# A change to a kernel

A Trainium2 kernel in raw Bass. Each change is traced through the code before it is run; then its result is given, and at the end why.

## The inputs

From the reference program:

~~~python
kernel_name = 'mk_gnn_resnorm_d1_gnn_r32_19520d'
_drawn_inputs = setup_inputs
def setup_inputs(seed: int=0):
    np.random.seed(seed)
    _w = jnp.asarray
    def _rec_inputs():
        import jax
        import jax.numpy as jnp
        _gk = jax.random.key(seed)
        x = -0.0008691 + 1 * jax.random.normal(jax.random.fold_in(_gk, 1), (3125, 64), jnp.float32)
        _s = jax.random.randint(jax.random.fold_in(_gk, 2), (25000,), 0, 3125, jnp.int32)
        _d = jax.random.randint(jax.random.fold_in(_gk, 3), (25000,), 0, 3125, jnp.int32)
        _loop = jnp.arange(3125, dtype=jnp.int32)
        src = jnp.concatenate([_s, _d, _loop])
        dst = jnp.concatenate([_d, _s, _loop])
        _o = jnp.argsort(dst, stable=True)
        src = src[_o]
        dst = dst[_o]
        edge_attr_8 = -0.000153872 + 1.00011 * jax.random.normal(jax.random.fold_in(_gk, 12), (53125, 8), jnp.float32)
        return (x, src, dst, edge_attr_8)
    x, src, dst, edge_attr_8 = _rec_inputs()
    def _L0_gnn_setup():
        import jax, jax.numpy as jnp
        import numpy as np
        N_NODES = 625
        N_EDGES = 31250
        C = 64
        H = 64
        N_BASIS = 8
        key = jax.random.key(seed)
        ks = jax.random.split(key, 10)
        def glorot(k, shape):
            fan_in, fan_out = (shape[0], shape[1])
            lim = np.sqrt(6.0 / (fan_in + fan_out)).astype(np.float32)
            return jax.random.uniform(k, shape, jnp.float32, -lim, lim)
        return {'p': jax.random.normal(ks[0], (N_NODES, C), jnp.float32), 'idx_i': jax.random.randint(ks[1], (N_EDGES,), 0, N_NODES), 'idx_j': jax.random.randint(ks[2], (N_EDGES,), 0, N_NODES), 'basis': jax.random.normal(ks[3], (N_EDGES, N_BASIS), jnp.float32), 'pp_W': glorot(ks[4], (C, C)), 'pp_b': jnp.zeros((C,), jnp.float32), 'pi_W1': glorot(ks[5], (2 * C, H)), 'pi_b1': jnp.zeros((H,), jnp.float32), 'pi_W2': glorot(ks[6], (H, H * N_BASIS)), 'ii_W': glorot(ks[7], (H, C)), 'ii_b': jnp.zeros((C,), jnp.float32)}
    _L0_gnn_all = _L0_gnn_setup()
    _L0_gnn_in = {k: v for k, v in _L0_gnn_all.items() if k in ('pp_W', 'pp_b', 'pi_W1', 'pi_b1', 'pi_W2', 'ii_W', 'ii_b')}
    del _L0_gnn_all
    return {'x': x, 'src': src, 'dst': dst, 'edge_attr_8': edge_attr_8, 'L0_gnn_pp_W': _L0_gnn_in['pp_W'], 'L0_gnn_pp_b': _L0_gnn_in['pp_b'], 'L0_gnn_pi_W1': _L0_gnn_in['pi_W1'], 'L0_gnn_pi_b1': _L0_gnn_in['pi_b1'], 'L0_gnn_pi_W2': _L0_gnn_in['pi_W2'], 'L0_gnn_ii_W': _L0_gnn_in['ii_W'], 'L0_gnn_ii_b': _L0_gnn_in['ii_b']}
def setup_inputs(seed=0):
    import zlib
    import numpy as np
    out = dict(_drawn_inputs(seed))
    spreads = {'L0_gnn_pp_b': (0.0, 0.1), 'L0_gnn_pi_b1': (0.0, 0.1), 'L0_gnn_ii_b': (0.0, 0.1)}
    factors = {}
    for name, (base, spread) in spreads.items():
        noise = np.random.default_rng([zlib.crc32(name.encode()), seed]).standard_normal(out[name].shape)
        drawn = base * np.exp(spread * noise) if base else spread * noise
        out[name] = jnp.asarray(drawn.astype(out[name].dtype))
    for name, factor in factors.items():
        out[name] = (out[name] * factor).astype(out[name].dtype)
    return out
~~~

## The kernel

This version passes the check below. Parts that the changes do not touch are left out, as marked.

~~~python
import concourse.bass as bass
from concourse import mybir
from contextlib import ExitStack
F32 = mybir.dt.float32
F16 = mybir.dt.float16
BF16 = mybir.dt.bfloat16
I32 = mybir.dt.int32
U32 = mybir.dt.uint32
ALU = mybir.AluOpType
ACT = mybir.ActivationFunctionType
AX = mybir.AxisListType
def gnn_residual_norm_kernel(nc, x, src, dst, basis, pp_w, pp_b, pi_w1, pi_b1, pi_w2, ii_w, ii_b, out):
    P = 128
    N, C = x.shape
    E = src.shape[0]
    NB = basis.shape[1]
    H = ii_w.shape[0]
    TG = 4
    DVE_TILE = 1
    TA = TG - 1
    TP = 2 * TG
    EP = P * TP
    PAIRS = -(-E // EP)
    GROUPS = 2 * PAIRS
    TILES = GROUPS * TG
    LAST = E - (PAIRS - 1) * EP
    LFULL, LREST = LAST // TP, LAST % TP
    assert PAIRS >= 4 and LFULL and LREST and C == H == 64
    HALF = (N + 1) // 2 + 1
    REST = N - HALF
    SB_COLS = HALF // 4
    assert HALF % 4 == 0 and SB_COLS <= 512
    BLK = -(-HALF // P)
    FULL = HALF // BLK
    HTAIL = (HALF - FULL * BLK, REST - FULL * BLK)
    USED = FULL + 1
    assert all(0 < n < BLK for n in HTAIL) and 96 <= FULL < P
    TABLE_CHUNKS = ((0, 8), (8, BLK))
    assert max(HTAIL) <= 8 and REST // BLK == FULL
    SPRAY = FULL // 16 * 16
    CHUNKS = [(lo, min(lo + 4, BLK)) for lo in range(0, BLK, 4)]
    b_parts_table = nc.dram_tensor("b_parts_table", (N + P, 2 * H), F16, kind="Internal").ap()
    a_table = nc.dram_tensor("a_table", (N, H), F32, kind="Internal").ap()
    b_table = nc.dram_tensor("b_table", (N + 1, H), F32, kind="Internal").ap()
    beyond_table = nc.dram_tensor("beyond_table", (PAIRS * EP,), F16, kind="Internal").ap()
    ctx = ExitStack()
    with ctx:
        def sb(name, shape, dt=F32):
            return ctx.enter_context(nc.sbuf_tensor(name, shape, dt))
        def sem(name):
            return ctx.enter_context(nc.semaphore(name))
        bank = [ctx.enter_context(nc.psum_tensor(f"bank{i}", [P, 512], F32)) for i in range(8)]
# ... lines 53 to 55 left out
        BASE = 256
        WIN = TG * P // 2
        index = sb("index", [P, 3, TILES], I32)
# ... lines 59 to 61 left out
        basis_sb = sb("basis_sb", [P, TILES, NB])
        x_sb = sb("x_sb", [P, 2, BLK, C])
# ... lines 64 to 68 left out
        iib_row = sb("iib_row", [P, C])
        iiw_sb = sb("iiw_sb", [H, C])
        ident = sb("ident", [P, P])
        node_i = sb("node_i", [P, HALF], I32)
        node_row = sb("node_row", [P, HALF], F16)
# ... lines 74 to 76 left out
        ab_sb = sb("ab_sb", [P, 2, 2, BLK, H])
# ... lines 78 to 82 left out
        src_f = sb("src_f", [P, TILES])
        upper = sb("upper", [P, TILES])
        valid = sb("valid", [P, TILES])
        dst_f = sb("dst_f", [P, TILES])
        base_row = sb("base_row", [1, PAIRS])
        beyond = sb("beyond", [P, TILES], F16)
# ... lines 89 to 92 left out
        flags = sb("flags", [1, GROUPS], I32)
        ones = sb("ones", [P, P])
        b_parts = sb("b_parts", [P, 2, BLK, 2, H], F16)
        place = sb("place", [P, TILES, 3])
# ... lines 97 to 106 left out
        prod = sb("prod", [P, 2, TG, NB + 1, C])
# ... lines 108 to 115 left out
        x_sum = sb("x_sum", [P, 2, BLK])
        xc = sb("xc", [P, 2, BLK, C])
        centre = sb("centre", [P, P])
        mean_of = sb("mean_of", [P, P])
        var = sb("var", [P, 2, BLK])
        std = sb("std", [P, 2, BLK])
        rstd = sb("rstd", [P, 2, BLK])
        eps = sb("eps", [P, 1])
        root_eps = sb("root_eps", [P, 1])
        s_index = sem("s_index")
        s_basis = sem("s_basis")
        s_iib = sem("s_iib")
        s_x = sem("s_x")
# ... lines 129 to 134 left out
        s_iota = sem("s_iota")
# ... lines 136 to 138 left out
        s_xc = sem("s_xc")
        s_p1 = sem("s_p1")
        s_th = sem("s_th")
        s_a_ps = sem("s_a_ps")
        s_b_ps = sem("s_b_ps")
        s_a = sem("s_a")
        s_b = sem("s_b")
        s_w2t = sem("s_w2t")
        s_w2c = sem("s_w2c")
        s_v = sem("s_v")
        s_vc = sem("s_vc")
        s_a_table = sem("s_a_table")
        s_b_table = sem("s_b_table")
        s_b_parts = sem("s_b_parts")
        s_b_parts_table = sem("s_b_parts_table")
        s_zeros = sem("s_zeros")
        s_edge_i = sem("s_edge_i")
        s_base = sem("s_base")
        s_beyond = sem("s_beyond")
        s_beyond_table = sem("s_beyond_table")
        s_outside = sem("s_outside")
        s_flags = sem("s_flags")
        extra = sem("extra")
# ... lines 162 to 165 left out
        windowed = sem("windowed")
# ... lines 167 to 188 left out
        s_centre = sem("s_centre")
# ... lines 190 to 194 left out
        stored = sem("stored")
        block = ctx.enter_context(nc.Block())
        def by_partition(t):
            return [t[h * HALF:h * HALF + FULL * BLK, :].rearrange("(p j) c -> p j c", j=BLK) for h in range(2)]
        def last_nodes(t, h):
            lo = h * HALF + FULL * BLK
            return t[lo:lo + HTAIL[h], :].rearrange("(o j) c -> o j c", o=1)
        first_x = x[0:USED * BLK, :].rearrange("(p j) c -> p j c", j=BLK)
        second_x = by_partition(x)[1]
        def write_table(eng, table, rows_of, h, ready, done):
            for lo, hi in TABLE_CHUNKS:
                eng.wait_ge(ready, (hi + 3) // 4)
                eng.dma_start(by_partition(table)[h][:, lo:hi, :], rows_of[0:FULL, h, lo:hi, :]).then_inc(done, 16)
                if lo == 0:
                    eng.dma_start(last_nodes(table, h), rows_of[FULL:USED, h, 0:HTAIL[h], :]).then_inc(done, 16)
        N_TABLE = 16 * 2 * (len(TABLE_CHUNKS) + 1)
        b_parts_rows = b_parts[:, :, :, :, :].rearrange("p h j a k -> p h j (a k)")
        @block.sync
        def _(sp):
            sp.dma_start(x_sb[0:SPRAY, 0, :, :], first_x[0:SPRAY, :, :]).then_inc(s_x, 16)
            sp.dma_start(x_sb[0:SPRAY, 1, :, :], second_x[0:SPRAY, :, :]).then_inc(s_x, 16)
            sp.dma_start(x_sb[SPRAY:USED, 0, :, :], first_x[SPRAY:USED, :, :]).then_inc(s_x, 16)
            sp.wait_ge(s_pre, 1)
            whole = (PAIRS - 1) * EP
            for i, v in ((2, dst), (0, src)):
                sp.dma_start(index[:, i, 0:TILES - TP].rearrange("p (q t) -> p q t", t=TP),
                             v[0:whole].rearrange("(q p t) -> p q t", p=P, t=TP)).then_inc(s_index, 16)
                sp.dma_start(index[0:LFULL, i, TILES - TP:TILES],
                             v[whole:E - LREST].rearrange("(p t) -> p t", t=TP)).then_inc(s_index, 16)
                sp.dma_start(index[LFULL:LFULL + 1, i, TILES - TP:TILES - TP + LREST],
                             v[E - LREST:E].rearrange("(p t) -> p t", p=1)).then_inc(s_index, 16)
            def load_beyond(i):
                sp.dma_start(win_beyond[:, :], beyond_table[bass.ds(i * EP, EP)].rearrange("(o e) -> o e", o=1).to_broadcast([P, EP])
                             ).then_inc(win_beyond_loaded, 16)
            def load_rows(i):
                first = sp.value_load(index[0:1, 2, bass.ds(TP * i, 1)], min_val=0, max_val=N - 1)
                sp.dma_start(win_rows[:, :, :].rearrange("p a k -> p (a k)"), b_parts_table[bass.ds(first, P), :]
                             ).then_inc(win_rows_loaded, 16)
            sp.wait_ge(s_beyond, 1)
            table = beyond_table.rearrange("(q p t) -> p q t", p=P, t=TP)
            by_pair = beyond[:, :].rearrange("p (q t) -> p q t", t=TP)
            sp.dma_start(table[:, 0:2, :], by_pair[:, 0:2, :]).then_inc(s_beyond_table, 16)
            sp.dma_start(table[:, 2:PAIRS, :], by_pair[:, 2:PAIRS, :]).then_inc(s_beyond_table, 16)
            write_table(sp, a_table, ab_sb[:, 0], 0, s_a, s_a_table)
            sp.wait_ge(s_beyond_table, 32)
            load_beyond(0)
            for h in range(2):
                write_table(sp, b_parts_table, b_parts_rows, h, s_b_parts, s_b_parts_table)
            sp.wait_ge(s_zeros, 1)
            sp.dma_start(b_parts_table[N:N + P, :], zeros[:, 0:2 * H].bitcast(F16)).then_inc(s_b_parts_table, 16)
            sp.dma_start(b_table[N:N + 1, :], zeros[0:1, 0:2 * H].bitcast(F32)).then_inc(s_b_table, 16)
            sp.dma_start(basis_sb[:, 0:TILES - TP, :].rearrange("p (q t) b -> p q (t b)", t=TP),
                         basis[0:whole, :].rearrange("(q p t) b -> p q (t b)", p=P, t=TP)).then_inc(s_basis, 16)
            sp.dma_start(basis_sb[0:LFULL, TILES - TP:TILES, :],
                         basis[whole:E - LREST, :].rearrange("(p t) b -> p t b", t=TP)).then_inc(s_basis, 16)
            sp.dma_start(basis_sb[LFULL:LFULL + 1, TILES - TP:TILES - TP + LREST, :],
                         basis[E - LREST:E, :].rearrange("(p t) b -> p t b", p=1)).then_inc(s_basis, 16)
            sp.wait_ge(s_index, 16 * 6)
            sp.wait_ge(s_b_parts_table, N_TABLE + 16)
            load_rows(0)
            write_table(sp, b_table, ab_sb[:, 1], 0, s_b, s_b_table)
            def load_window(i):
                sp.wait_ge(win_hot_ready, i)
                load_beyond(i)
                sp.wait_ge(windowed, 2 * i)
                load_rows(i)
            with sp.Fori(1, PAIRS) as i:
                load_window(i)
            for q, (lo, hi) in enumerate(CHUNKS):
                sp.wait_ge(normed, q + 1)
                for h, whole in enumerate(by_partition(out)):
                    sp.dma_start(whole[:, lo:hi, :], y[0:FULL, h, lo:hi, :]).then_inc(stored, 16)
                    if lo == 0:
                        sp.dma_start(last_nodes(out, h), y[FULL:USED, h, 0:HTAIL[h], :]).then_inc(stored, 16)
            sp.wait_ge(stored, 16 * (2 * len(CHUNKS) + 2))
        @block.gpsimd
        def _(pool):
            pool.memset(w_diag[:, :, :], 0.0)
            pool.memset(w1_diag[:, :, :, :], 0.0).then_inc(s_wclear, 1)
# ... lines 274 to 281 left out
            def fetch(slot, i, done, **how):
                for t in range(TG):
                    pool.indirect_dma_start(
                        rows[:, slot, t, :], None, (a_table, b_table)[i][:, :],
                        bass.IndirectOffsetOnAxis(stage[:, slot, i, t:t + 1].bitcast(U32), 0), **how
                    ).then_inc(done, 16)
            def gather(g, pair, slot, first):
                pool.wait_ge(staged, g + 1)
                if not first:
                    pool.wait_ge(h_added, g - 1)
                pool.sem_inc(pool_turns, 1)
                fetch(slot, 0, gathered[slot])
                outside_here = pool.value_load(flags[0:1, bass.ds(g, 1)], min_val=0, max_val=P * TG)
                with pool.If(outside_here > 0):
                    pool.wait_ge(gathered[slot], TG * 16 * (pair + 1))
                    pool.sem_inc(pool_turns, 1)
                    fetch(slot, 1, extra, compute_op=ALU.add)
                    pool.reg_add(extra_due, extra_due, TG * 16)
                    pool.wait_ge(extra, extra_due)
                pool.sem_inc(rows_whole, 1)
# ... lines 302 to 316 left out
            pool.reg_mov(extra_due, 0)
            pool.wait_ge(s_flags, 1)
            pool.wait_ge(s_a_table, N_TABLE)
            pool.wait_ge(s_b_table, N_TABLE + 16)
            gather(0, 0, 0, True)
            gather(1, 0, 1, True)
            gather(2, 1, 0, False)
# ... lines 324 to 336 left out
        def _(dve):
            v = nc.vector
            step = [0]
            def chain(inst):
                step[0] += 1
                inst.then_inc(s_dve, 1)
                dve.wait_ge(s_dve, step[0])
            v.memset(index[:, :, TILES - TP:TILES], 0)
            v.memset(basis_sb[:, TILES - TP:TILES, :], 0.0).then_inc(s_pre, 1)
            v.memset(zeros[:, :], 0.0).then_inc(s_zeros, 1)
            v.memset(ones[:, :], 1.0)
            v.memset(eps[:, :], 1e-5)
            v.memset(agg[:, HALF:USED * BLK], 0.0)
            dve.wait_ge(s_x, 16 * 6)
            for lo, hi in CHUNKS:
                v.tensor_copy(x_pairs[0:USED, lo:hi, :, :].rearrange("p j h c -> p h j c"), x_sb[0:USED, :, lo:hi, :]).then_inc(s_pairs, 1)
            dve.wait_ge(s_ident, 2)
            v.tensor_copy(ident16[:, :], ident[:, :])
            dve.wait_ge(s_index, 16 * 6)
            v.tensor_copy(base_row[:, :], index[0:1, 2, 0:TILES:TP]).then_inc(s_base, 1)
            chain(v.tensor_copy(dst_f[:, :], index[:, 2, :]))
            for b, (lo, hi) in enumerate(CHUNKS):
                dve.wait_ge(s_xt, b + 1)
                v.tensor_copy(x_turned[:, lo * USED:hi * USED], bank[b][:, 0:(hi - lo) * USED]).then_inc(s_xc, 1)
            dve.wait_ge(s_edge_i, 2)
            v.tensor_scalar(valid[:, :], edge_i[:, :], float(E), None, ALU.is_lt)
            v.tensor_tensor(beyond[:, :].rearrange("p (q t) -> p q t", t=TP),
                                  dst_f[:, :].rearrange("p (q t) -> p q t", t=TP),
                                  bank[3][:, BASE:BASE + PAIRS].unsqueeze(2).to_broadcast([P, PAIRS, TP]), ALU.subtract
                                  ).then_inc(s_beyond, 1)
# ... lines 367 to 374 left out
            v.tensor_reduce(outside_n[:, :], outside[:, :].rearrange("p (g t) -> p g t", t=TG), axis=AX.X,
                            op=ALU.add).then_inc(s_outside, 1)
            chain(v.tensor_tensor(from_n[:, :], from_n[:, :], inside[:, :], ALU.mult))
            chain(v.tensor_tensor(index[:, 1, :], from_n[:, :], dst_f[:, :], ALU.add))
            def stage_index(g, slot):
                v.tensor_copy(stage[:, slot, :, :], index[:, 0:2, bass.ds(TG * g, TG)]).then_inc(staged, 1)
            stage_index(0, 0)
            stage_index(1, 1)
            def window_one_hot(i, first):
                dve.wait_ge(win_beyond_loaded, 16 * (i + 1))
                if not first:
                    dve.wait_ge(windowed, 2 * i)
                v.tensor_scalar(win_hot[:, :, :].rearrange("n p t -> n (p t)"), win_beyond[:, :], lane[:, 0:1], None,
                                ALU.is_equal).then_inc(win_hot_ready, 1)
            dve.wait_ge(s_w1, 16 * 3)
            for q, (lo, hi) in enumerate(CHUNKS):
                dve.wait_ge(s_a_ps, q + 1)
                v.tensor_tensor(ab_sb[0:USED, 0, :, lo:hi, :],
                                bank[q][0:USED, 0:(hi - lo) * P].rearrange("p (j h c) -> p h j c", h=2, c=H),
                                b1_row[0:USED, :, :].unsqueeze(2).to_broadcast([USED, 2, hi - lo, H]), ALU.add).then_inc(s_a, 1)
            window_one_hot(0, True)
            v.tensor_copy(flags[:, :], bank[3][0:1, BASE:BASE + GROUPS]).then_inc(s_flags, 1)
            for q, (lo, hi) in enumerate(CHUNKS):
                dve.wait_ge(s_b, q + 1)
                v.tensor_tensor(b_parts[0:USED, :, lo:hi, 1, :], ab_sb[0:USED, 1, :, lo:hi, :], b_parts[0:USED, :, lo:hi, 0, :],
                                ALU.subtract).then_inc(s_b_parts, 1)
            dve.wait_ge(s_w2t, 1)
            v.tensor_copy(w2_turned[:, :, :, :],
                          bank[4][0:H, :].rearrange("j (b k) -> j b k", k=H).unsqueeze(2).to_broadcast([H, NB, 2, H])
                          ).then_inc(s_w2c, 1)
            dve.wait_ge(s_v, 1)
            chain(v.tensor_copy(v_f[:, :], bank[5][:, :]))
            chain(v.tensor_copy(v_parts[:, 0, :], v_f[:, :]))
            v.tensor_tensor(v_parts[:, 1, :], v_f[:, :], v_parts[:, 0, :], ALU.subtract).then_inc(s_vc, 1)
            dve.wait_ge(s_iota, 1)
            v.tensor_copy(node_row[:, :], node_i[:, :])
            chain(v.tensor_copy(src_f[:, :], index[:, 0, :]))
            chain(v.tensor_scalar(upper[:, :], src_f[:, :], float(HALF), None, ALU.is_ge))
            v.scalar_tensor_tensor(out=place[:, :, 0], in0=upper[:, :], scalar=-float(HALF), in1=src_f[:, :],
                                   op0=ALU.mult, op1=ALU.add)
            chain(v.tensor_tensor(place[:, :, 2], upper[:, :], valid[:, :], ALU.mult))
            chain(v.tensor_tensor(place[:, :, 1], valid[:, :], place[:, :, 2], ALU.subtract))
            chain(v.memset(mean_of[:, :], 0.0))
            for h in range(2):
                last = v.memset(mean_of[64 * h:64 * h + 64, C * h:C * h + C], 1.0 / C)
            chain(last)
            v.tensor_tensor(centre[:, :], ident[:, :], mean_of[:, :], ALU.subtract).then_inc(s_centre, 1)
            chain(v.tensor_reduce(x_sum[0:USED, :, :], x_sb[0:USED, :, :, :], axis=AX.X, op=ALU.add))
            chain(v.scalar_tensor_tensor(out=xc[0:USED, :, :, :].rearrange("p h j c -> p (h j) c"),
                                         in0=x_sum[0:USED, :, :].rearrange("p h j -> p (h j)").unsqueeze(2).to_broadcast([USED, 2 * BLK, C]),
                                         scalar=-1.0 / C, in1=x_sb[0:USED, :, :, :].rearrange("p h j c -> p (h j) c"),
                                         op0=ALU.mult, op1=ALU.add))
            chain(v.tensor_scalar(xc[0:USED, :, :, :], xc[0:USED, :, :, :], 2.0, None, ALU.mult))
            dve.wait_ge(s_basis, 16 * 3)
            dve.wait_ge(s_iib, 16)
            chain(v.tensor_copy(prod[:, :, :, NB, :].rearrange("p s t c -> p (s t) c"),
                                iib_row[:, :].unsqueeze(1).to_broadcast([P, 2 * TG, C])))
            def take_h(g, pair, slot, stage_next):
                dve.wait_ge(gathered[slot], TG * 16 * (pair + 1))
                dve.wait_ge(rows_whole, g + 1)
                if stage_next:
                    stage_index(g + 2, slot)
                dve.wait_ge(windowed, g + 1)
                v.tensor_tensor(h_sb[:, slot, :, :], rows[:, slot, :, :],
                                turn_ps[slot][:, WIN:WIN + TG * H].rearrange("p (t k) -> p t k", k=H),
                                ALU.add).then_inc(h_added, 1)
                v.tensor_copy(basis_g[:, slot, :, :], basis_sb[:, bass.ds(TG * g, TG), :])
                dve.wait_ge(h_added, g + 1)
                v.tensor_copy(h_parts[:, slot, :, 0, :], h_sb[:, slot, :, :]).then_inc(h_high, 1)
                dve.wait_ge(h_high, g + 1)
                v.tensor_tensor(h_parts[:, slot, :, 1, :], h_sb[:, slot, :, :], h_parts[:, slot, :, 0, :],
                                ALU.subtract).then_inc(h_ready, 1)
            def products(g, slot):
                dve.wait_ge(hv_ready, TG * g + DVE_TILE + 1)
                v.tensor_tensor(prod[:, slot, DVE_TILE, 0:NB, :],
                                hv_ps[DVE_TILE % 2][:, :].rearrange("p (b c) -> p b c", c=C),
                                basis_g[:, slot, DVE_TILE, :].unsqueeze(2).to_broadcast([P, NB, C]),
                                ALU.mult).then_inc(dve_products, 1)
            def sum_products(g, slot):
                dve.wait_ge(act_products, TA * (g + 1))
                dve.wait_ge(dve_products, g + 1)
                v.tensor_reduce(z_sb[:, slot, :, :], prod[:, slot, :, :, :].rearrange("p t b c -> p t c b"),
                                axis=AX.X, op=ALU.add).then_inc(z_ready, 1)
            def one_hots(g, slot, first):
                if not first:
                    dve.wait_ge(parts_ready, g - 1)
                v.tensor_copy(place_g[:, slot, :, :], place[:, bass.ds(TG * g, TG), :]).then_inc(placed, 1)
                dve.wait_ge(placed, g + 1)
                if not first:
                    dve.wait_ge(scattered, TG * (g - 1))
                for t in range(TG):
                    v.tensor_scalar(onehot[:, slot, t, :], node_row[:, :], place_g[:, slot, t, 0:1], None,
                                    ALU.is_equal).then_inc(onehot_ready, 1)
            def group(g, pair, slot, first, more=True):
                take_h(g, pair, slot, more)
                if slot == 1 and more:
                    window_one_hot(pair + 1, False)
                sum_products(g - 1, 1 - slot)
                products(g, slot)
                one_hots(g - 1, 1 - slot, first)
            take_h(0, 0, 0, True)
            products(0, 0)
            for g in (1, 2, 3):
                group(g, g // 2, g % 2, g < 3)
            with dve.Fori(2, PAIRS - 1) as i:
                for slot in range(2):
                    group(2 * i + slot, i, slot, False)
            for g in (GROUPS - 2, GROUPS - 1):
                group(g, PAIRS - 1, g % 2, False, more=False)
            sum_products(GROUPS - 1, 1)
            one_hots(GROUPS - 1, 1, False)
            for b in (0, 2):
                dve.wait_ge(sums_done, b + 1)
                v.tensor_copy(agg[:, b * SB_COLS:(b + 1) * SB_COLS], sums_ps[b][:, 0:SB_COLS]).then_inc(agg_ready, 1)
            for q, (lo, hi) in enumerate(CHUNKS):
# ... lines 490 to 504 left out
        def _(act):
            a = nc.scalar
            act.dma_start(x_sb[SPRAY:FULL, 1, :, :], second_x[SPRAY:FULL, :, :]).then_inc(s_x, 16)
            act.dma_start(x_sb[FULL:USED, 1, 0:HTAIL[1], :], last_nodes(x, 1)).then_inc(s_x, 16)
            act.dma_start(x_sb[FULL:USED, 1, HTAIL[1]:BLK, :], x[0:BLK - HTAIL[1], :].rearrange("(o j) c -> o j c", o=1)).then_inc(s_x, 16)
            act.wait_ge(s_wclear, 1)
            for h in range(2):
                part = slice(64 * h, 64 * h + 64)
                act.dma_start(w_diag[part, h, :], pp_w[:, :]).then_inc(s_w, 16)
                act.dma_start(ppb_col[part, :], pp_b.rearrange("(p o) -> p o", o=1)).then_inc(s_w, 16)
            for h in range(2):
# ... lines 516 to 525 left out
            for q, (lo, hi) in enumerate(CHUNKS):
                act.wait_ge(s_b_ps, q + 1)
                b_ps = bank[4 + q][0:USED, 0:(hi - lo) * P].rearrange("p (j h c) -> p h j c", h=2, c=H)
                a.activation(ab_sb[0:USED, 1, :, lo:hi, :], b_ps, ACT.Copy)
                a.activation(b_parts[0:USED, :, lo:hi, 0, :], b_ps, ACT.Copy).then_inc(s_b, 1)
            write_table(act, b_table, ab_sb[:, 1], 1, s_b, s_b_table)
            act.dma_start(iib_row[:, :], ii_b.rearrange("(o c) -> o c", o=1).to_broadcast([P, C])).then_inc(s_iib, 16)
            def copy_h(g, slot):
                act.wait_ge(h_transposed, g + 1)
                a.activation(h_turned[:, slot, :, :], turn_ps[slot][:, 0:TG * P // 2].bitcast(F16).rearrange("p (t e) -> p t e", e=P),
                             ACT.Copy).then_inc(h_copied, 1)
            def products(g, slot, t):
                act.wait_ge(hv_ready, TG * g + t + 1)
                for b in range(NB):
                    last = a.activation(prod[:, slot, t, b, :], hv_ps[t % 2][:, b * C:(b + 1) * C], ACT.Copy,
                                        scale=basis_g[:, slot, t, b:b + 1])
                last.then_inc(act_products, 1)
            def messages(g, slot, first):
                act.wait_ge(z_ready, g + 1)
                if not first:
                    act.wait_ge(parts_ready, g - 1)
                a.activation(msg[:, slot, :, :], z_sb[:, slot, :, :], ACT.Tanh)
                a.activation(split[:, slot, :, 0, :], z_sb[:, slot, :, :], ACT.Tanh).then_inc(activated, 1)
            def group(g, slot, first_messages, back=True):
                copy_h(g, slot)
                for t in range(TG):
                    if t != DVE_TILE:
                        products(g, slot, t)
                    if t == 0 and back:
                        messages(g - 1, 1 - slot, first_messages)
# ... lines 556 to 574 left out
        def _(pe):
            m = nc.tensor
            pe.wait_ge(s_ident, 2)
            for j in range(BLK):
                if j % 4 == 0:
                    pe.wait_ge(s_pairs, j // 4 + 1)
                last = m.transpose(bank[j // 4][:, (j % 4) * USED:(j % 4 + 1) * USED],
                                   x_pairs[0:USED, j, :, :].rearrange("p h c -> p (h c)"), ident[0:USED, 0:USED])
                if j == BLK - 1:
                    pe.wait_ge(s_base, 1)
                    last = m.matmul(bank[3][:, BASE:BASE + PAIRS], ones[0:1, :], base_row[:, :], start=True, stop=True)
                if j % 4 == 3 or j == BLK - 1:
                    last.then_inc(s_xt, 1)
            pe.wait_ge(s_w, 16 * 4)
            for b, (lo, hi) in enumerate(CHUNKS):
                pe.wait_ge(s_xc, b + 1)
                m.matmul(bank[4 + b][:, 0:(hi - lo) * USED], w_diag[:, :, :].rearrange("p h c -> p (h c)"),
                         x_turned[:, lo * USED:hi * USED], start=True, stop=True).then_inc(s_p1, 1)
            pe.wait_ge(s_w1, 16 * 3)
            for i, ready in enumerate((s_a_ps, s_b_ps)):
                for j in range(BLK):
                    pe.wait_ge(s_th, j // 4 + 1 if i == 0 else len(CHUNKS))
                    if i == 0 and j == BLK - 1:
                        pe.wait_ge(s_outside, 1)
# ... lines 599 to 622 left out
            def transpose_h(g, slot):
                pe.wait_ge(h_ready, g + 1)
                for t in range(TG):
                    last = m.transpose(turn_ps[slot][:, t * P // 2:(t + 1) * P // 2].bitcast(F16),
                                       h_parts[:, slot, t, :, :].rearrange("p a k -> p (a k)"), ident16[:, :])
                last.then_inc(h_transposed, 1)
# ... lines 629 to 654 left out
            def window_rows(g, pair, slot):
                pe.wait_ge(win_hot_ready, pair + 1)
                pe.wait_ge(win_rows_loaded, 16 * (pair + 1))
                for t in range(TG):
                    for part in range(2):
                        last = m.matmul(turn_ps[slot][:, WIN + t * H:WIN + (t + 1) * H], win_hot[:, :, TG * slot + t],
                                        win_rows[:, part, :], start=(part == 0), stop=(part == 1))
                last.then_inc(windowed, 1)
            def group(g, pair, slot, first=False, back=True, more=True):
                transpose_h(g, slot)
                for t in range(TG):
                    if back and t != 1:
                        scatter_tile(g - 2, slot, max(t - 1, 0))
                    times_v(g, slot, t, first)
                    if t == 1 and more:
                        window_rows(g + 1, pair + slot, 1 - slot)
                if back:
                    scatter_tile(g - 2, slot, TG - 1)
# ... lines 673 to 692 left out
_INS = ['x', 'src', 'dst', 'edge_attr_8', 'L0_gnn_pp_W', 'L0_gnn_pp_b', 'L0_gnn_pi_W1', 'L0_gnn_pi_b1',
        'L0_gnn_pi_W2', 'L0_gnn_ii_W', 'L0_gnn_ii_b']
def kernel(**inputs):
# ... lines 696 to 701 left out
    for name in _INS:
        a = _np.ascontiguousarray(inputs[name])
        arrays[f"in_{name}_dram"] = a
        args.append(nc.dram_tensor(f"in_{name}_dram", a.shape, _mybir.dt.from_np(a.dtype), kind="ExternalInput").ap())
    shape = inputs['x'].shape
    args.append(nc.dram_tensor("out_0_dram", tuple(shape), _mybir.dt.float32, kind="ExternalOutput").ap())
# ... lines 708 to 711 left out
~~~

## The check

Each version is built for the chip and then run in the instruction-level simulator with its race detector on. The run must end, and the outputs must be finite and agree with the reference within bounds. A version can fail by a data race, a semaphore race, a deadlock, NaN or inf, wrong values, a read of memory that it has not written, or a refusal by the build. The simulator fills memory that was never written with NaN and refuses most reads of bytes that still belong to an earlier tile. The race detector takes semaphore waits and drains, with what follows from them, as order. Queue order serves between TensorE's matmuls and transposes, except in the row-tile case below; on another engine it does not order a compute instruction's write after an earlier compute instruction's read, whatever the distance. It also counts as data races, when nothing orders them, two engines on one PSUM bank and 32-partition quadrant, reads included; two matmuls from different row tiles of one tiling mode into one bank and quadrant; and two Pool instructions in which different Q7 cores both read or both write the same 16 partitions, the cores being counted from each operand's start partition. A wait on an engine's compute instruction covers its earlier compute instructions. Most reads of SBUF or PSUM bytes last written under another tensor's name are refused, padding included.

## Change 1, to the kernel above

~~~diff
--- before.py
+++ after.py
@@ -24,6 +24,7 @@
     GROUPS = 2 * PAIRS
     TILES = GROUPS * TG
     LAST = E - (PAIRS - 1) * EP
+    EARLY = 2
     LFULL, LREST = LAST // TP, LAST % TP
     assert PAIRS >= 4 and LFULL and LREST and C == H == 64
     HALF = (N + 1) // 2 + 1
@@ -122,7 +123,9 @@
         rstd = sb("rstd", [P, 2, BLK])
         eps = sb("eps", [P, 1])
         root_eps = sb("root_eps", [P, 1])
-        s_index = sem("s_index")
+        s_dst = sem("s_dst")
+        s_src = sem("s_src")
+        s_first_basis = sem("s_first_basis")
         s_basis = sem("s_basis")
         s_iib = sem("s_iib")
         s_x = sem("s_x")
@@ -142,6 +145,7 @@
         s_a_ps = sem("s_a_ps")
         s_b_ps = sem("s_b_ps")
         s_a = sem("s_a")
+        s_b_high = sem("s_b_high")
         s_b = sem("s_b")
         s_w2t = sem("s_w2t")
         s_w2c = sem("s_w2c")
@@ -154,7 +158,10 @@
         s_zeros = sem("s_zeros")
         s_edge_i = sem("s_edge_i")
         s_base = sem("s_base")
+        s_base_ps = sem("s_base_ps")
+        s_eps = sem("s_eps")
         s_beyond = sem("s_beyond")
+        s_first_beyond = sem("s_first_beyond")
         s_beyond_table = sem("s_beyond_table")
         s_outside = sem("s_outside")
         s_flags = sem("s_flags")
@@ -216,13 +223,16 @@
             sp.dma_start(x_sb[SPRAY:USED, 0, :, :], first_x[SPRAY:USED, :, :]).then_inc(s_x, 16)
             sp.wait_ge(s_pre, 1)
             whole = (PAIRS - 1) * EP
-            for i, v in ((2, dst), (0, src)):
+            for i, v, done in ((2, dst, s_dst), (0, src, s_src)):
                 sp.dma_start(index[:, i, 0:TILES - TP].rearrange("p (q t) -> p q t", t=TP),
-                             v[0:whole].rearrange("(q p t) -> p q t", p=P, t=TP)).then_inc(s_index, 16)
+                             v[0:whole].rearrange("(q p t) -> p q t", p=P, t=TP)).then_inc(done, 16)
                 sp.dma_start(index[0:LFULL, i, TILES - TP:TILES],
-                             v[whole:E - LREST].rearrange("(p t) -> p t", t=TP)).then_inc(s_index, 16)
+                             v[whole:E - LREST].rearrange("(p t) -> p t", t=TP)).then_inc(done, 16)
                 sp.dma_start(index[LFULL:LFULL + 1, i, TILES - TP:TILES - TP + LREST],
-                             v[E - LREST:E].rearrange("(p t) -> p t", p=1)).then_inc(s_index, 16)
+                             v[E - LREST:E].rearrange("(p t) -> p t", p=1)).then_inc(done, 16)
+            by_pair = basis_sb[:, :, :].rearrange("p (q t) b -> p q (t b)", t=TP)
+            basis_by_pair = basis[0:whole, :].rearrange("(q p t) b -> p q (t b)", p=P, t=TP)
+            sp.dma_start(by_pair[:, 0:EARLY, :], basis_by_pair[:, 0:EARLY, :]).then_inc(s_first_basis, 16)
             def load_beyond(i):
                 sp.dma_start(win_beyond[:, :], beyond_table[bass.ds(i * EP, EP)].rearrange("(o e) -> o e", o=1).to_broadcast([P, EP])
                              ).then_inc(win_beyond_loaded, 16)
@@ -232,24 +242,18 @@
                              ).then_inc(win_rows_loaded, 16)
             sp.wait_ge(s_beyond, 1)
             table = beyond_table.rearrange("(q p t) -> p q t", p=P, t=TP)
-            by_pair = beyond[:, :].rearrange("p (q t) -> p q t", t=TP)
-            sp.dma_start(table[:, 0:2, :], by_pair[:, 0:2, :]).then_inc(s_beyond_table, 16)
-            sp.dma_start(table[:, 2:PAIRS, :], by_pair[:, 2:PAIRS, :]).then_inc(s_beyond_table, 16)
+            beyond_by_pair = beyond[:, :].rearrange("p (q t) -> p q t", t=TP)
+            sp.dma_start(table[:, 0:EARLY, :], beyond_by_pair[:, 0:EARLY, :]).then_inc(s_first_beyond, 16)
+            sp.dma_start(table[:, EARLY:PAIRS, :], beyond_by_pair[:, EARLY:PAIRS, :]).then_inc(s_beyond_table, 16)
             write_table(sp, a_table, ab_sb[:, 0], 0, s_a, s_a_table)
-            sp.wait_ge(s_beyond_table, 32)
+            sp.wait_ge(s_first_beyond, 16)
             load_beyond(0)
             for h in range(2):
                 write_table(sp, b_parts_table, b_parts_rows, h, s_b_parts, s_b_parts_table)
             sp.wait_ge(s_zeros, 1)
             sp.dma_start(b_parts_table[N:N + P, :], zeros[:, 0:2 * H].bitcast(F16)).then_inc(s_b_parts_table, 16)
             sp.dma_start(b_table[N:N + 1, :], zeros[0:1, 0:2 * H].bitcast(F32)).then_inc(s_b_table, 16)
-            sp.dma_start(basis_sb[:, 0:TILES - TP, :].rearrange("p (q t) b -> p q (t b)", t=TP),
-                         basis[0:whole, :].rearrange("(q p t) b -> p q (t b)", p=P, t=TP)).then_inc(s_basis, 16)
-            sp.dma_start(basis_sb[0:LFULL, TILES - TP:TILES, :],
-                         basis[whole:E - LREST, :].rearrange("(p t) b -> p t b", t=TP)).then_inc(s_basis, 16)
-            sp.dma_start(basis_sb[LFULL:LFULL + 1, TILES - TP:TILES - TP + LREST, :],
-                         basis[E - LREST:E, :].rearrange("(p t) b -> p t b", p=1)).then_inc(s_basis, 16)
-            sp.wait_ge(s_index, 16 * 6)
+            sp.wait_ge(s_dst, 16 * 3)
             sp.wait_ge(s_b_parts_table, N_TABLE + 16)
             load_rows(0)
             write_table(sp, b_table, ab_sb[:, 1], 0, s_b, s_b_table)
@@ -258,12 +262,23 @@
                 load_beyond(i)
                 sp.wait_ge(windowed, 2 * i)
                 load_rows(i)
-            with sp.Fori(1, PAIRS) as i:
+            cuts = [EARLY + (PAIRS - 1 - EARLY) * n // 3 for n in range(4)]
+            for n, (lo, hi) in enumerate(zip(cuts, cuts[1:])):
+                if n:
+                    sp.wait_ge(windowed, n)
+                sp.dma_start(by_pair[:, lo:hi, :], basis_by_pair[:, lo:hi, :]).then_inc(s_basis, 16)
+            sp.dma_start(basis_sb[0:LFULL, TILES - TP:TILES, :],
+                         basis[whole:E - LREST, :].rearrange("(p t) b -> p t b", t=TP)).then_inc(s_basis, 16)
+            sp.dma_start(basis_sb[LFULL:LFULL + 1, TILES - TP:TILES - TP + LREST, :],
+                         basis[E - LREST:E, :].rearrange("(p t) b -> p t b", p=1)).then_inc(s_basis, 16)
+            load_window(1)
+            sp.wait_ge(s_beyond_table, 16)
+            with sp.Fori(2, PAIRS) as i:
                 load_window(i)
             for q, (lo, hi) in enumerate(CHUNKS):
                 sp.wait_ge(normed, q + 1)
-                for h, whole in enumerate(by_partition(out)):
-                    sp.dma_start(whole[:, lo:hi, :], y[0:FULL, h, lo:hi, :]).then_inc(stored, 16)
+                for h, rows_out in enumerate(by_partition(out)):
+                    sp.dma_start(rows_out[:, lo:hi, :], y[0:FULL, h, lo:hi, :]).then_inc(stored, 16)
                     if lo == 0:
                         sp.dma_start(last_nodes(out, h), y[FULL:USED, h, 0:HTAIL[h], :]).then_inc(stored, 16)
             sp.wait_ge(stored, 16 * (2 * len(CHUNKS) + 2))
@@ -294,6 +309,7 @@
                 outside_here = pool.value_load(flags[0:1, bass.ds(g, 1)], min_val=0, max_val=P * TG)
                 with pool.If(outside_here > 0):
                     pool.wait_ge(gathered[slot], TG * 16 * (pair + 1))
+                    pool.wait_ge(s_b_table, N_TABLE + 16)
                     pool.sem_inc(pool_turns, 1)
                     fetch(slot, 1, extra, compute_op=ALU.add)
                     pool.reg_add(extra_due, extra_due, TG * 16)
@@ -317,7 +333,6 @@
             pool.reg_mov(extra_due, 0)
             pool.wait_ge(s_flags, 1)
             pool.wait_ge(s_a_table, N_TABLE)
-            pool.wait_ge(s_b_table, N_TABLE + 16)
             gather(0, 0, 0, True)
             gather(1, 0, 1, True)
             gather(2, 1, 0, False)
@@ -341,25 +356,26 @@
                 step[0] += 1
                 inst.then_inc(s_dve, 1)
                 dve.wait_ge(s_dve, step[0])
+            v.memset(eps[:, :], 1e-5).then_inc(s_eps, 1)
             v.memset(index[:, :, TILES - TP:TILES], 0)
             v.memset(basis_sb[:, TILES - TP:TILES, :], 0.0).then_inc(s_pre, 1)
             v.memset(zeros[:, :], 0.0).then_inc(s_zeros, 1)
             v.memset(ones[:, :], 1.0)
-            v.memset(eps[:, :], 1e-5)
             v.memset(agg[:, HALF:USED * BLK], 0.0)
             dve.wait_ge(s_x, 16 * 6)
             for lo, hi in CHUNKS:
                 v.tensor_copy(x_pairs[0:USED, lo:hi, :, :].rearrange("p j h c -> p h j c"), x_sb[0:USED, :, lo:hi, :]).then_inc(s_pairs, 1)
             dve.wait_ge(s_ident, 2)
             v.tensor_copy(ident16[:, :], ident[:, :])
-            dve.wait_ge(s_index, 16 * 6)
-            v.tensor_copy(base_row[:, :], index[0:1, 2, 0:TILES:TP]).then_inc(s_base, 1)
-            chain(v.tensor_copy(dst_f[:, :], index[:, 2, :]))
             for b, (lo, hi) in enumerate(CHUNKS):
                 dve.wait_ge(s_xt, b + 1)
                 v.tensor_copy(x_turned[:, lo * USED:hi * USED], bank[b][:, 0:(hi - lo) * USED]).then_inc(s_xc, 1)
+            dve.wait_ge(s_dst, 16 * 3)
+            v.tensor_copy(base_row[:, :], index[0:1, 2, 0:TILES:TP]).then_inc(s_base, 1)
+            chain(v.tensor_copy(dst_f[:, :], index[:, 2, :]))
             dve.wait_ge(s_edge_i, 2)
             v.tensor_scalar(valid[:, :], edge_i[:, :], float(E), None, ALU.is_lt)
+            dve.wait_ge(s_base_ps, 1)
             v.tensor_tensor(beyond[:, :].rearrange("p (q t) -> p q t", t=TP),
                                   dst_f[:, :].rearrange("p (q t) -> p q t", t=TP),
                                   bank[3][:, BASE:BASE + PAIRS].unsqueeze(2).to_broadcast([P, PAIRS, TP]), ALU.subtract
@@ -376,6 +392,7 @@
                             op=ALU.add).then_inc(s_outside, 1)
             chain(v.tensor_tensor(from_n[:, :], from_n[:, :], inside[:, :], ALU.mult))
             chain(v.tensor_tensor(index[:, 1, :], from_n[:, :], dst_f[:, :], ALU.add))
+            dve.wait_ge(s_src, 16 * 3)
             def stage_index(g, slot):
                 v.tensor_copy(stage[:, slot, :, :], index[:, 0:2, bass.ds(TG * g, TG)]).then_inc(staged, 1)
             stage_index(0, 0)
@@ -392,12 +409,13 @@
                 v.tensor_tensor(ab_sb[0:USED, 0, :, lo:hi, :],
                                 bank[q][0:USED, 0:(hi - lo) * P].rearrange("p (j h c) -> p h j c", h=2, c=H),
                                 b1_row[0:USED, :, :].unsqueeze(2).to_broadcast([USED, 2, hi - lo, H]), ALU.add).then_inc(s_a, 1)
+            v.tensor_copy(flags[:, :], bank[3][0:1, BASE:BASE + GROUPS]).then_inc(s_flags, 1)
+            for q, (lo, hi) in enumerate(CHUNKS):
+                dve.wait_ge(s_b_high, q + 1)
+                v.tensor_tensor(b_parts[0:USED, :, lo:hi, 1, :],
+                                bank[4 + q][0:USED, 0:(hi - lo) * P].rearrange("p (j h c) -> p h j c", h=2, c=H),
+                                b_parts[0:USED, :, lo:hi, 0, :], ALU.subtract).then_inc(s_b_parts, 1)
             window_one_hot(0, True)
-            v.tensor_copy(flags[:, :], bank[3][0:1, BASE:BASE + GROUPS]).then_inc(s_flags, 1)
-            for q, (lo, hi) in enumerate(CHUNKS):
-                dve.wait_ge(s_b, q + 1)
-                v.tensor_tensor(b_parts[0:USED, :, lo:hi, 1, :], ab_sb[0:USED, 1, :, lo:hi, :], b_parts[0:USED, :, lo:hi, 0, :],
-                                ALU.subtract).then_inc(s_b_parts, 1)
             dve.wait_ge(s_w2t, 1)
             v.tensor_copy(w2_turned[:, :, :, :],
                           bank[4][0:H, :].rearrange("j (b k) -> j b k", k=H).unsqueeze(2).to_broadcast([H, NB, 2, H])
@@ -406,29 +424,6 @@
             chain(v.tensor_copy(v_f[:, :], bank[5][:, :]))
             chain(v.tensor_copy(v_parts[:, 0, :], v_f[:, :]))
             v.tensor_tensor(v_parts[:, 1, :], v_f[:, :], v_parts[:, 0, :], ALU.subtract).then_inc(s_vc, 1)
-            dve.wait_ge(s_iota, 1)
-            v.tensor_copy(node_row[:, :], node_i[:, :])
-            chain(v.tensor_copy(src_f[:, :], index[:, 0, :]))
-            chain(v.tensor_scalar(upper[:, :], src_f[:, :], float(HALF), None, ALU.is_ge))
-            v.scalar_tensor_tensor(out=place[:, :, 0], in0=upper[:, :], scalar=-float(HALF), in1=src_f[:, :],
-                                   op0=ALU.mult, op1=ALU.add)
-            chain(v.tensor_tensor(place[:, :, 2], upper[:, :], valid[:, :], ALU.mult))
-            chain(v.tensor_tensor(place[:, :, 1], valid[:, :], place[:, :, 2], ALU.subtract))
-            chain(v.memset(mean_of[:, :], 0.0))
-            for h in range(2):
-                last = v.memset(mean_of[64 * h:64 * h + 64, C * h:C * h + C], 1.0 / C)
-            chain(last)
-            v.tensor_tensor(centre[:, :], ident[:, :], mean_of[:, :], ALU.subtract).then_inc(s_centre, 1)
-            chain(v.tensor_reduce(x_sum[0:USED, :, :], x_sb[0:USED, :, :, :], axis=AX.X, op=ALU.add))
-            chain(v.scalar_tensor_tensor(out=xc[0:USED, :, :, :].rearrange("p h j c -> p (h j) c"),
-                                         in0=x_sum[0:USED, :, :].rearrange("p h j -> p (h j)").unsqueeze(2).to_broadcast([USED, 2 * BLK, C]),
-                                         scalar=-1.0 / C, in1=x_sb[0:USED, :, :, :].rearrange("p h j c -> p (h j) c"),
-                                         op0=ALU.mult, op1=ALU.add))
-            chain(v.tensor_scalar(xc[0:USED, :, :, :], xc[0:USED, :, :, :], 2.0, None, ALU.mult))
-            dve.wait_ge(s_basis, 16 * 3)
-            dve.wait_ge(s_iib, 16)
-            chain(v.tensor_copy(prod[:, :, :, NB, :].rearrange("p s t c -> p (s t) c"),
-                                iib_row[:, :].unsqueeze(1).to_broadcast([P, 2 * TG, C])))
             def take_h(g, pair, slot, stage_next):
                 dve.wait_ge(gathered[slot], TG * 16 * (pair + 1))
                 dve.wait_ge(rows_whole, g + 1)
@@ -472,10 +467,23 @@
                 sum_products(g - 1, 1 - slot)
                 products(g, slot)
                 one_hots(g - 1, 1 - slot, first)
+            dve.wait_ge(s_first_basis, 16)
             take_h(0, 0, 0, True)
+            dve.wait_ge(s_iota, 1)
+            v.tensor_copy(node_row[:, :], node_i[:, :])
+            chain(v.tensor_copy(src_f[:, :], index[:, 0, :]))
+            chain(v.tensor_scalar(upper[:, :], src_f[:, :], float(HALF), None, ALU.is_ge))
+            v.scalar_tensor_tensor(out=place[:, :, 0], in0=upper[:, :], scalar=-float(HALF), in1=src_f[:, :],
+                                   op0=ALU.mult, op1=ALU.add)
+            chain(v.tensor_tensor(place[:, :, 2], upper[:, :], valid[:, :], ALU.mult))
+            chain(v.tensor_tensor(place[:, :, 1], valid[:, :], place[:, :, 2], ALU.subtract))
+            dve.wait_ge(s_iib, 16)
+            chain(v.tensor_copy(prod[:, :, :, NB, :].rearrange("p s t c -> p (s t) c"),
+                                iib_row[:, :].unsqueeze(1).to_broadcast([P, 2 * TG, C])))
             products(0, 0)
             for g in (1, 2, 3):
                 group(g, g // 2, g % 2, g < 3)
+            dve.wait_ge(s_basis, 16 * 5)
             with dve.Fori(2, PAIRS - 1) as i:
                 for slot in range(2):
                     group(2 * i + slot, i, slot, False)
@@ -483,6 +491,17 @@
                 group(g, PAIRS - 1, g % 2, False, more=False)
             sum_products(GROUPS - 1, 1)
             one_hots(GROUPS - 1, 1, False)
+            chain(v.memset(mean_of[:, :], 0.0))
+            for h in range(2):
+                last = v.memset(mean_of[64 * h:64 * h + 64, C * h:C * h + C], 1.0 / C)
+            chain(last)
+            v.tensor_tensor(centre[:, :], ident[:, :], mean_of[:, :], ALU.subtract).then_inc(s_centre, 1)
+            chain(v.tensor_reduce(x_sum[0:USED, :, :], x_sb[0:USED, :, :, :], axis=AX.X, op=ALU.add))
+            chain(v.scalar_tensor_tensor(out=xc[0:USED, :, :, :].rearrange("p h j c -> p (h j) c"),
+                                         in0=x_sum[0:USED, :, :].rearrange("p h j -> p (h j)").unsqueeze(2).to_broadcast([USED, 2 * BLK, C]),
+                                         scalar=-1.0 / C, in1=x_sb[0:USED, :, :, :].rearrange("p h j c -> p (h j) c"),
+                                         op0=ALU.mult, op1=ALU.add))
+            chain(v.tensor_scalar(xc[0:USED, :, :, :], xc[0:USED, :, :, :], 2.0, None, ALU.mult))
             for b in (0, 2):
                 dve.wait_ge(sums_done, b + 1)
                 v.tensor_copy(agg[:, b * SB_COLS:(b + 1) * SB_COLS], sums_ps[b][:, 0:SB_COLS]).then_inc(agg_ready, 1)
@@ -507,6 +526,8 @@
             act.dma_start(x_sb[SPRAY:FULL, 1, :, :], second_x[SPRAY:FULL, :, :]).then_inc(s_x, 16)
             act.dma_start(x_sb[FULL:USED, 1, 0:HTAIL[1], :], last_nodes(x, 1)).then_inc(s_x, 16)
             act.dma_start(x_sb[FULL:USED, 1, HTAIL[1]:BLK, :], x[0:BLK - HTAIL[1], :].rearrange("(o j) c -> o j c", o=1)).then_inc(s_x, 16)
+            act.wait_ge(s_eps, 1)
+            a.activation(root_eps[:, :], eps[:, :], ACT.Tanh)
             act.wait_ge(s_wclear, 1)
             for h in range(2):
                 part = slice(64 * h, 64 * h + 64)
@@ -526,8 +547,11 @@
             for q, (lo, hi) in enumerate(CHUNKS):
                 act.wait_ge(s_b_ps, q + 1)
                 b_ps = bank[4 + q][0:USED, 0:(hi - lo) * P].rearrange("p (j h c) -> p h j c", h=2, c=H)
-                a.activation(ab_sb[0:USED, 1, :, lo:hi, :], b_ps, ACT.Copy)
-                a.activation(b_parts[0:USED, :, lo:hi, 0, :], b_ps, ACT.Copy).then_inc(s_b, 1)
+                a.activation(b_parts[0:USED, :, lo:hi, 0, :], b_ps, ACT.Copy).then_inc(s_b_high, 1)
+            for q, (lo, hi) in enumerate(CHUNKS):
+                b_ps = bank[4 + q][0:USED, 0:(hi - lo) * P].rearrange("p (j h c) -> p h j c", h=2, c=H)
+                act.wait_ge(s_b_parts, q + 1)
+                a.activation(ab_sb[0:USED, 1, :, lo:hi, :], b_ps, ACT.Copy).then_inc(s_b, 1)
             write_table(act, b_table, ab_sb[:, 1], 1, s_b, s_b_table)
             act.dma_start(iib_row[:, :], ii_b.rearrange("(o c) -> o c", o=1).to_broadcast([P, C])).then_inc(s_iib, 16)
             def copy_h(g, slot):
@@ -580,9 +604,6 @@
                     pe.wait_ge(s_pairs, j // 4 + 1)
                 last = m.transpose(bank[j // 4][:, (j % 4) * USED:(j % 4 + 1) * USED],
                                    x_pairs[0:USED, j, :, :].rearrange("p h c -> p (h c)"), ident[0:USED, 0:USED])
-                if j == BLK - 1:
-                    pe.wait_ge(s_base, 1)
-                    last = m.matmul(bank[3][:, BASE:BASE + PAIRS], ones[0:1, :], base_row[:, :], start=True, stop=True)
                 if j % 4 == 3 or j == BLK - 1:
                     last.then_inc(s_xt, 1)
             pe.wait_ge(s_w, 16 * 4)
@@ -590,6 +611,10 @@
                 pe.wait_ge(s_xc, b + 1)
                 m.matmul(bank[4 + b][:, 0:(hi - lo) * USED], w_diag[:, :, :].rearrange("p h c -> p (h c)"),
                          x_turned[:, lo * USED:hi * USED], start=True, stop=True).then_inc(s_p1, 1)
+                if b == 1:
+                    pe.wait_ge(s_base, 1)
+                    pe.wait_ge(s_xc, len(CHUNKS))
+                    m.matmul(bank[3][:, BASE:BASE + PAIRS], ones[0:1, :], base_row[:, :], start=True, stop=True).then_inc(s_base_ps, 1)
             pe.wait_ge(s_w1, 16 * 3)
             for i, ready in enumerate((s_a_ps, s_b_ps)):
                 for j in range(BLK):
~~~

### Trace

1. Inventory, in diff order.
- `EARLY = 2`. `s_index` splits into `s_dst` and `s_src`. New semaphores are `s_first_basis`, `s_b_high`, `s_base_ps`, `s_eps` and `s_first_beyond`.
- SP index loads post to two semaphores. The basis load is cut into an early part, three cuts and two tail DMAs. The `beyond_table` store has two semaphores, and the first window load leaves the loop.
- Pool: the `s_b_table` wait moves into the `If`.
- DVE: `eps` memset first; `base_row` after the `x_turned` copies; `s_base_ps` and `s_src` waits; `b_parts` low half read from banks 4-7; `flags` and `window_one_hot(0)` exchanged. Place, `prod` and centring blocks move later.
- ACT: early `root_eps` Tanh; the b copies split into two loops.
- PE: the base matmul into bank 3 moves into the `w_diag` loop.

2. Constants. N=3125 and E=53125 give EP=1024, PAIRS=52, GROUPS=104, TILES=416, LAST=901, LFULL=112, LREST=5. HALF=1564, BLK=13, FULL=120, USED=121, four CHUNKS. N_TABLE is 16*2*3=96.

3. Index semaphores. Each of `s_dst` and `s_src` gets three DMAs, 48, and every printed wait is `16 * 3`. `base_row`, `dst_f` and SP's `value_load` read row 2 behind `s_dst`. `stage_index` reads rows 0:2 behind `s_src`, and row 1 is written by a chained DVE instruction. `src_f` comes later. Lines 367 to 374 are left out; the printed tail uses only `outside`, `from_n`, `inside` and `dst_f`. Full-count waits make these sound.

4. Base matmul. Does moving it race in bank 3? Before it, PE waits `s_base` 1 and `s_xc` 4, so DVE's copy of bank 3 columns 0:121 is complete. It writes columns 256:308. DVE reads them after `s_base_ps` 1. PE's next bank 3 write, at j == 12, waits `s_outside`, a later DVE increment. `ones` was written by DVE before `s_base`. PE meanwhile writes banks 6 and 7.

5. Can that wait cycle? DVE's four `x_turned` copies need only `s_xt`, which PE posts in the earlier transpose loop, still four increments. `base_row` then needs only loads. PE at b == 1 therefore proceeds, and `s_base_ps` releases DVE. No cycle.

6. Bank sharing in the b copies. ACT's first loop reads bank 4+q and posts `s_b_high`; DVE waits `s_b_high` q+1 and reads bank 4+q; ACT's second loop waits `s_b_parts` q+1 before reading it again. While DVE is on bank 4, ACT may be on 5, 6 or 7 in the first loop; in the second it is on a bank DVE has left. The PSUM page of the Trainium skill says even reads by two engines collide per bank and quadrant; these never share one.

7. Operands there: DVE takes one PSUM input and one fp16 SBUF input, with SBUF output, so the one-PSUM-input limit holds. Values are the same fp32 minus its fp16 part. Part 0 and part 1 are disjoint bytes.

8. PE reuse of banks 4 to 7 after the b phase. `s_b` q+1 now follows both ACT reads and, through `s_b_parts`, the DVE read of bank 4+q. A PE wait on `s_b` therefore covers more than before. However, `s_b_parts` no longer implies ACT's last copies, as it formerly did through DVE's `s_b` wait. Does PE wait on `s_b` itself with enough count? Lines 599 to 622 and 629 to 654 are left out. Bank 4 needed some ACT wait already, because the w2 result goes there; for the others the point stays open and shows no fault.

9. Flags and window order. `flags` follows all four a copies, as before, so its bank 3 source has the same ordering. `win_hot_ready` 1 is now later than the flags and b reads, which strengthens any PE wait on it. SP's `load_beyond(0)` needs `s_first_beyond` and the a-table writes only, neither behind `window_one_hot(0)`.

10. `beyond_table`. The first store covers pairs 0 and 1, elements 0:2048, with `s_first_beyond` 16. `load_beyond(0)` and `load_beyond(1)` read exactly those. `Fori(2, PAIRS)` starts after `s_beyond_table` 16, one DMA. Pair 2 and pair 51 are covered. The destination `win_beyond` is still guarded by `win_hot_ready` i.

11. Basis. Cuts are 2+49n//3: 2, 18, 34, 51. Three cuts plus two tails are five DMAs, 80, matching `16 * 5`. Groups 0 to 3 read tiles 0:16, pairs 0 and 1, behind `s_first_basis`. Group 4, the first in the loop, follows the 80 wait. The last pair's padding was zeroed before `s_pre`, and SP waited for that.

12. Do SP's waits on `windowed` 1 and 2 deadlock? Both group 0 and group 1 windows use pair 0, so they need `win_hot_ready` 1 and `win_rows_loaded` 16, both issued beforehand. Window 1 is inside PE's group 0 after `transpose_h(0)`, needing `h_ready` 1 from `take_h(0)`. That needs `gathered`, `windowed` 1 and `s_first_basis`, not `s_basis`. SP's b_table half precedes the cuts, so an `If` taken by Pool also completes. Then `load_window(1)` has `win_hot_ready` 1 and `windowed` 2; DVE reaches `window_one_hot(1)` in group 1 and gets 32. `times_v` is left out; its first two tiles have two hv banks.

13. `s_b_table` in the `If`: totals are SP 48 + ACT 48 + zero row 16 = 112 = N_TABLE+16. The only printed reader of `b_table` is `fetch(slot, 1, ...)`, behind it. The unconditional fetch reads `a_table`, still behind 96.

14. Moved DVE blocks. `node_row` and `place` are complete before `one_hots(0)` in group 1; the unchained `place[:, :, 0]` is covered by the later chain waits. The `prod[..., NB, :]` copy may run beside ACT's products, but those write b < 8, disjoint bytes. It is chained before `sum_products`. Chain counts stay valid since no chain sits in a loop body. `x_sb` is not rewritten in printed lines.

15. `s_centre` now fires after all groups. A PE wait on it before the group loop would hang. `centre` serves the final normalisation, and the PE tail (lines 673 to 692) is left out; no printed line waits earlier. `xc` is chained before DVE's tail.

16. `root_eps`: ACT reads `eps` after `s_eps` 1, a DVE memset placed first. Any tail rewrite of `root_eps` is behind many PE and DVE round trips that wait on ACT's later increments. Tanh of 1e-5 is finite.

17. Weighing. No printed line fails. The riskiest new access is ACT's second read of banks 4 to 7 beside DVE and PE; `act.wait_ge(s_b_parts, q + 1)` closes the DVE side, and the moved `s_b` increment marks it for PE. The remaining doubt is in unseen PE waits (steps 8 and 15). The forecast is a pass.

Verdict before the run: it passes the check (chance of passing: 82 in 100).

### Result

The version failed with a semaphore race.

~~~text
SemaphoreRace: The program ends on core 0 but no engine of the core is ordered after these semaphore increments. Wait for each on core 0 before the program ends (a plain Pool drain also waits for Pool's own DMAs):
  semaphore $129 s_b_table: Activation (I-1119) (incremented it to 16), Activation (I-1120) (incremented it to 32), Activation (I-1122) (incremented it to 48), 3 more, and last SP (I-106) (incremented it to 112)
~~~

## Trying a fix

The message says that no engine is ordered after the increments of `s_b_table` when the program ends. It names Activation's to 16, 32 and 48 and SP's last to 112; three more are cut. The code agrees: SP's half posts 3 * 16, ACT's half 3 * 16 and the zero row 16, so 112 = N_TABLE + 16. Change 1 removed Pool's unconditional `pool.wait_ge(s_b_table, N_TABLE + 16)` and left the only printed wait inside `pool.If(outside_here > 0)`. When no group enters that branch, nobody observes the seven DMAs. Step 13 matched the count but not the path. The repair can supply one unconditional wait for 112. At SP's end it leaves the gathers free of `b_table`, as the change intends. The other new or split semaphores keep unconditional printed waits.

~~~diff
--- before.py
+++ after.py
@@ -282,4 +282,5 @@
                     if lo == 0:
                         sp.dma_start(last_nodes(out, h), y[FULL:USED, h, 0:HTAIL[h], :]).then_inc(stored, 16)
+            sp.wait_ge(s_b_table, N_TABLE + 16)
             sp.wait_ge(stored, 16 * (2 * len(CHUNKS) + 2))
         @block.gpsimd
~~~

Every path now has SP wait for 112, the exact total of the seven DMAs, so all are ordered before the end. The `If` keeps its own wait for readers. No deadlock comes from the new line: both table halves and the zero row are issued long before it and none depends on it. The remaining risk is a fault hidden behind this one, in values or in left-out PE waits; an end-of-program report makes an earlier race unlikely. Chance of passing: 91 in 100.

The patched version passed the check.

The run confirms that one unconditional wait for all 112 removes the report and that nothing hidden behind it fails this check; the patched version was not run on a chip. The patch cures the fault: SP really waits for the DMAs. It gives up no part of the change, since Pool's gathers still start without `b_table`. The same wait before SP's output loop would also give the order, but the stores would then be ordered behind `b_table` too; that variant was not run.

## Why change 1 failed

The rule comes from the message itself: before the program ends, some engine must be ordered after every semaphore increment of a DMA. Before the change, Pool's wait ahead of `gather(0, 0, 0, True)` gave that order whatever the flags held. That no branch was taken in this run follows from the message: in a taken branch Pool would have waited for all 112. What an early end would do on a chip is not run; the Trainium skill's page "DMA: Bandwidth & Descriptors" states that a DMA's data have landed only at the full count.

The trace in hindsight. Step 13 stopped short. Its count of 112 and its finding that the one printed reader is "behind it" hold, and there it closed. It asked only whether a read precedes its wait; it did not ask who waits for the DMAs when `outside_here > 0` is false. SP's closing wait named only `stored`. Listing each DMA semaphore with a wait on every path would have exposed it, although the end-of-program rule is spelled out only by the message. Step 1 saw the move and passed on.

Step 17's choice of riskiest access was therefore misplaced: banks 4 to 7 were not the reported fault, and the patched version keeps the bank order of step 6 unchanged. Its "No printed line fails" is false, and so is its claim that the remaining doubt lay in unseen PE waits: the fault lay in the printed Pool lines.

To carry over. When a change moves a DMA semaphore's only wait into a conditional branch, check that on the path that skips the branch some engine is still ordered after every increment before the program ends, even if every reader sits inside the branch. Here the increments are those of DMAs, and one wait for their full count gives that order.
